# A change to a kernel

A Trainium2 kernel in raw Bass. Each change is traced through the code before it is run; then its result is given, and at the end why.

## The inputs

From the reference program:

~~~python
kernel_name = 'mk_adaln_d2_jaxref_r8_a2eda2'
~~~

The reference program's inputs, by name, type and shape:

~~~text
L0_attn_tokens: float32 [32, 256, 128]
L0_attn_norm_w: float32 [128]
L0_attn_Wq: float32 [128, 1024]
L0_attn_Wkv: float32 [128, 1024]
L0_attn_Wout: float32 [512, 128]
L0_attn_q_gamma: float32 [16, 64]
L0_attn_k_gamma: float32 [8, 64]
L0_ffn_gate_w: float32 [16, 128]
L0_ffn_bias_e: float32 [16]
L0_ffn_up_w: float32 [16, 64, 128]
L0_ffn_down_w: float32 [16, 128, 64]
L0_ffn_shared_up: float32 [256, 128]
L0_ffn_shared_down: float32 [128, 256]
L0_c: float32 [32, 128]
L0_wmod: float32 [128, 768]
L1_attn_W_DQ: float32 [128, 32]
L1_attn_W_UQ: float32 [32, 128]
L1_attn_W_QR: float32 [32, 64]
L1_attn_W_DKV: float32 [128, 32]
L1_attn_W_UK: float32 [32, 128]
L1_attn_W_UV: float32 [32, 128]
L1_attn_W_KR: float32 [128, 4]
L1_attn_W_O: float32 [128, 128]
L1_ffn_w1_w: float32 [512, 128]
L1_ffn_w1_s: float32 [512]
L1_ffn_w2_w: float32 [512, 128]
L1_ffn_w2_s: float32 [512]
L1_ffn_h1_w: float32 [512, 512]
L1_ffn_h1_s: float32 [512]
L1_ffn_h2_w: float32 [512, 512]
L1_ffn_h2_s: float32 [512]
L1_ffn_w3_w: float32 [128, 512]
L1_ffn_w3_s: float32 [128]
L1_c: float32 [32, 128]
L1_wmod: float32 [128, 768]
~~~

## The kernel

This version passes the check below. Parts that the changes do not touch are left out, as marked.

~~~python
from contextlib import ExitStack
import numpy as np
import concourse.bass as bass
from concourse import mybir
F32 = mybir.dt.float32
F16 = mybir.dt.float16
I32 = mybir.dt.int32
ALU = mybir.AluOpType
ACT = mybir.ActivationFunctionType
AX = mybir.AxisListType
P = 128
B, N, D = 32, 256, 128
TT = N // P
TILES = B * TT
LN_EPS = 1e-5
QH, KH, DH = 16, 8, 64
G2 = QH // KH
HPG = 4
GROUPS = QH // HPG
QW, KW = QH * DH, KH * DH
# ... lines 21 to 24 left out
NG, EG = 4, 4
TOPG, TOPK, ROUTED = 2, 4, 2.5
H1, DC, DR, LAT = 16, 8, 4, 32
# ... lines 28 to 30 left out
BANK = 512
# ... lines 32 to 38 left out
def tensors(nc, ctx, name, dt=F32, **shapes):
    return {key: ctx.enter_context(nc.sbuf_tensor(f"{name}_{key}", list(shape), dt)) for key, shape in shapes.items()}
X_LOADS = 8
class Core:
    def __init__(self, nc, ctx):
        def sb(name, shape, dt=F32):
            return ctx.enter_context(nc.sbuf_tensor(name, shape, dt))
# ... lines 46 to 54 left out
        self.mod = sb("mod", [P, 2, 6, B])
        self.id32 = sb("id32", [P, P])
# ... lines 57 to 83 left out
    for _ in range(turns):
        pe.transpose(bank[:, 0:P], c.id32[:, :], c.id32[:, :])
ADD_STEPS = 3
def add_to_x(dve, c, s_st, n, tiles, out):
    xt = c.x[:, n * tiles:(n + 1) * tiles, :]
    dve.tensor_tensor(xt, xt, out.rearrange("p (t d) -> p t d", t=tiles), ALU.add).then_inc(s_st, 1)
# ... lines 90 to 102 left out
def setup(nc, c, ins, weights):
    with ExitStack() as ctx:
        def sb(name, shape, dt=F32):
            return ctx.enter_context(nc.sbuf_tensor(name, shape, dt))
        def sem(name):
            return ctx.enter_context(nc.semaphore("su_" + name))
# ... lines 109 to 120 left out
        block = ctx.enter_context(nc.Block())
        @block.sync
        def _(sp):
            for l in range(2):
                sp.dma_start(cin[l][:, :], ins[f"L{l}_c"]).then_inc(s_c[l], 16)
                sp.dma_start(wmod[l][:, :], ins[f"L{l}_wmod"]).then_inc(s_c[l], 16)
            load_x(sp, c, ins, 0)
            attention0_load(sp, weights, ins)
            load_x(sp, c, ins, 1)
        @block.gpsimd
        def _(gp):
            gp.memset(c.id32[:, :], 0.0).then_inc(s_id, 1)
            gp.memset(c.id16[:, :], 0.0).then_inc(s_id, 1)
            gp.wait_ge(s_id, 2)
            for m in (c.id32, c.id16):
                gp.affine_select(out=m[:, :], in_=m[:, :], compare_op=ALU.not_equal, fill=1.0,
                                 base=0, pattern=[[-1, P]], channel_multiplier=1).then_inc(s_id, 1)
        @block.scalar
        def _(act):
            for l in range(2):
                act.wait_ge(s_c[l], 32)
                act.activation(sg[l][:, :], cin[l][:, :], ACT.Exp, scale=-1.0).then_inc(s_exp, 1)
            act.wait_ge(weights.s_loaded, 16 * ATTENTION0_LOADS)
            for key in ("wq", "wkv"):
                act.activation(weights[key][:, :], weights[key][:, :], ACT.Copy, scale=weights["nw"][:, 0:1]).then_inc(s_prep, 1)
        @block.tensor
        def _(pe):
            pe.wait_ge(s_id, 4)
            keep_busy(pe, c, psw, 22)
            pe.wait_ge(s_silu, 2)
            for l in range(2):
                last = pe.transpose(psc[:, l * B:(l + 1) * B], sg[l][:, :], c.id32[0:B, 0:B])
            last.then_inc(s_cT, 1)
            pe.wait_ge(s_cTs, 1)
            for l in range(2):
                pe.wait_ge(s_c[l], 32)
                for j in range(6):
                    last = pe.matmul(psm[:, l, j * B:(j + 1) * B], wmod[l][:, j * D:(j + 1) * D],
                                     cT[:, l, :], start=True, stop=True)
            last.then_inc(s_mod, 1)
            keep_busy(pe, c, psw, 10)
        @block.vector
        def _(dve):
# ... lines 164 to 214 left out
def attention0(nc, c, weights, later, following):
    with ExitStack() as ctx:
        def sb(name, shape, dt=F32):
            return ctx.enter_context(nc.sbuf_tensor(name, shape, dt))
        def sem(name):
            return ctx.enter_context(nc.semaphore('a_' + name))
        wq, wkv, wo, gam, gk = (weights[key] for key in ('wq', 'wkv', 'wo', 'gam', 'gk'))
# ... lines 222 to 225 left out
        LN = MS + TT
# ... lines 227 to 233 left out
        xn, hsq = sb('xn', [P, TT, D]), sb('hsq', [D, N])
        hT = [sb(f'hT{k}', [D, N]) for k in range(2)]
# ... lines 236 to 239 left out
        st, ag = sb('st', [P, 2 * TT, 6]), sb('ag', [P, 2 * TT, 2])
        va = [sb(f'va{k}', [P, TT, KH, VW]) for k in range(2)]
        th = sb('th', [P, SC])
        pr = [sb(f'pr{k}', [P, SC]) for k in range(2)]
        rl = [sb(f'rl{k}', [P, TT, G2]) for k in range(2)]
# ... lines 245 to 253 stand in the diff
        OF_BLOCK = (0, 1, 2, 0, 1, 2)
# ... lines 255 to 257 left out
        s_prep, s_gam, s_ls, s_ln, s_turned, s_taken = (sem(x) for x in ('prep', 'gam', 'ls', 'ln', 'turned', 'taken'))
        s_xn, s_xT, s_hT, s_hsq, s_ms, s_msv = (sem(x) for x in ('xn', 'xT', 'hT', 'hsq', 'ms', 'msv'))
        s_qk, s_sq, s_qg, s_ss, s_f, s_qn, s_hi, s_lo, s_ql = (
            sem(x) for x in ('qk', 'sq', 'qg', 'ss', 'f', 'qn', 'hi', 'lo', 'ql'))
        s_qt, s_qs, s_kt, s_ks = (sem(x) for x in ('qt', 'qs', 'kt', 'ks'))
# ... lines 263 to 278 stand in the diff
                    sp.wait_ge(s_sc, 4 * (n - 1))
                sp.wait_ge(s_ks, 2 * n + 2)
                sp.dma_start(k2[k][0:DH, :, :], k1[k][DH:P, :, :]).then_inc(s_k2, 16)
                sp.dma_start(k2[k][DH:P, :, :], k1[k][0:DH, :, :]).then_inc(s_k2, 16)
                if n == 1:
                    later(sp)
        def pe_transpose_x(pe, n):
# ... lines 286 to 288 left out
            for t in range(TT):
                last = pe.transpose(pW[1][:, t * P:(t + 1) * P], xn[:, t, :], c.id32[:, :])
            last.then_inc(s_xT, 1)
        def pe_mean_square(pe, n):
            pe.wait_ge(s_hsq, n + 1)
            for t in range(TT):
                last = pe.matmul(pW[1][:, t:t + 1], hsq[:, t * P:(t + 1) * P], ones[:, :], start=True, stop=True)
            last.then_inc(s_ms, 1)
        def pe_values(pe, n, t):
# ... lines 298 to 306 left out
            pe.matmul(pW[(2, 0)[t]][:, :], hT[n % 2][:, t * P:(t + 1) * P], wkv[:, KW:2 * KW], start=True, stop=True).then_inc(s_v, 1)
        def pe_project_qk(pe, n, m):
            if m == 0:
                pe.wait_ge(s_hT, n + 1)
# ... lines 311 to 324 left out
            elif m == 4:
                if n:
                    pe.wait_ge(s_qs, 4 * n - 2)
# ... lines 328 to 334 stand in the diff
            w = wkv[:, 0:KW] if b == 2 else wq[:, b * BANK:(b + 1) * BANK]
            pe.matmul(pW[BANK_OF[m]][:, :], hT[n % 2][:, t * P:(t + 1) * P], w, start=True, stop=True).then_inc(s_qk, 1)
        def pe_turn_k(pe, n, t):
            pe.wait_ge(s_lo, 2 * n + t + 1)
            if n >= 2:
                pe.wait_ge(s_at, 2 * n - 3 + t)
# ... lines 341 to 344 left out
            out = pW[1 - t][:, :].bitcast(F16)
# ... lines 346 to 348 left out
        def pe_turn_q(pe, n, i):
# ... lines 350 to 354 left out
                pe.wait_ge(s_qg, 6 * n + 11 + t)
# ... lines 356 to 362 stand in the diff
            last.then_inc(s_qt, 1)
# ... lines 364 to 393 left out
        def pe_heads_back(pe, n, t):
            if t == 0:
# ... lines 396 to 402 left out
                else:
                    pe.wait_ge(s_at, 2 * n - 1)
# ... lines 405 to 408 left out
            else:
                pe.wait_ge(s_at, 2 * n)
            for j in range(KW // P):
                last = pe.transpose(pW[1 - t][:, j * P:(j + 1) * P], as_[:, t, j * P:(j + 1) * P], c.id32[:, :])
            last.then_inc(s_aT, 1)
        def pe_out_project(pe, n):
            pe.wait_ge(s_at, 2 * n + 2)
# ... lines 416 to 418 left out
                pe.wait_ge(s_va, 2 * B - 1)
# ... lines 420 to 429 stand in the diff
                pe.wait_ge(following.s_loaded, 16 * MOE_LOADS)
                pe.wait_ge(s_th, 4 * B)
# ... lines 432 to 443 stand in the diff
                if 0 <= n - 1 < B:
# ... lines 445 to 488 left out
                if 0 <= n - 1 < B:
                    if n == B:
                        pe_turn_following(pe, 6)
                        keep_busy(pe, c, pO[0], 6)
# ... lines 493 to 504 left out
                if 0 <= n + 1 < B:
# ... lines 506 to 511 stand in the diff
                    pe_project_qk(pe, n + 2, 5)
# ... lines 513 to 518 left out
        def dve_ln(dve, n, step):
            if n + 2 >= B:
                return
            if step == 0:
# ... lines 523 to 525 left out
                for t in range(TT):
                    last = dve.bn_stats(st[:, t, :], c.x[:, (n + 2) * TT + t, :])
# ... lines 528 to 542 left out
        def dve_normalise(dve, n):
# ... lines 544 to 548 left out
            for t in range(TT):
                tile = n * TT + t
                scale = c.rs[:, tile:tile + 1] if n < 2 else rr[:, LN + t:LN + t + 1]
# ... lines 552 to 611 left out
        def dve_outputs(dve, n, p):
            dve.wait_ge(s_pv, 8 * n + p + 1)
            o = pO[p % 2][:, 0:TT * G2 * VW].rearrange('p (t g w) -> p t g w', t=TT, w=VW)
            dve.reciprocal(rl[p % 2][:, :, :], o[:, :, :, DH]).then_inc(s_rl, 1)
            dve.wait_ge(s_rl, 8 * n + p + 1)
            if n or p >= 2:
                dve.wait_ge(s_as, 8 * n + p - 1)
            dve.tensor_tensor(on[p % 2][:, :, :, :], o[:, :, :, 0:DH], rl[p % 2][:, :, :].unsqueeze(3).broadcast_to((P, TT, G2, DH)), ALU.mult).then_inc(s_on, 1)
# ... lines 620 to 623 left out
        def dve_take_q(dve, n, i):
            j, t = i // 2, i % 2
            dve.wait_ge(s_qt, 4 * n + i + 1)
            if i == 0 and n >= 2:
# ... lines 628 to 644 stand in the diff
        def _(dve):
            for n in range(-3, B + 1):
# ... lines 647 to 659 left out
                if n == B:
                    dve.wait_ge(s_st, ADD_STEPS * (B - 1))
# ... lines 662 to 702 left out
                    dve_outputs(dve, n, 5)
# ... lines 704 to 718 stand in the diff
            act.wait_ge(s_xT, n + 1)
            if n >= 2:
                act.wait_ge(s_v, 2 * n - 2)
            act.activation(hT[n % 2][:, :], pW[1][:, 0:N], ACT.Identity, scale=c.mod[:, 0, 1, n:n + 1], bias=c.mod[:, 0, 0, n:n + 1]).then_inc(s_hT, 1)
            act.wait_ge(s_hT, n + 1)
            if n >= 1:
                act.wait_ge(s_ms, n)
            act.activation(hsq[:, :], hT[n % 2][:, :], ACT.Square).then_inc(s_hsq, 1)
        def act_square_qk(act, n, m):
            t, b = m // 3, OF_BLOCK[m]
            act.wait_ge(s_qk, 6 * n + m + 1)
            if b == 0 and (n or t):
                act.wait_ge(s_ss, 2 * n + t)
            act.activation(sq[:, b * BANK:(b + 1) * BANK], pW[BANK_OF[m]][:, :], ACT.Square).then_inc(s_sq, 1)
        def act_hi(act, n, u, t):
# ... lines 734 to 740 left out
            act.activation(to[:, t, :, 0:DH], x.rearrange('p (h d) -> p h d', d=DH), ACT.Copy).then_inc(s_hi, 1)
        def act_take_k(act, n, t):
            act.wait_ge(s_kt, 2 * n + t + 1)
# ... lines 744 to 752 stand in the diff
                act.wait_ge(s_pr, 4 * n + g)
            act.activation(th[:, :], pS[:, :], ACT.Tanh, scale=1.0 / SOFTCLAMP).then_inc(s_th, 1)
        def act_exp(act, n, g):
# ... lines 756 to 758 left out
            act.activation(pr[g % 2][:, :], th[:, :], ACT.Exp, scale=SOFTCLAMP * DH ** (-0.5)).then_inc(s_pr, 1)
        def act_take_heads(act, n, t):
            if t == 0 and n >= 1:
                act.wait_ge(s_o, n)
            act.wait_ge(s_aT, 2 * n + t + 1)
            act.activation(at[:, :, t * P:(t + 1) * P], pW[1 - t][:, :].rearrange('p (j i) -> p j i', i=P), ACT.Copy).then_inc(s_at, 1)
        def act_take_following(act, m):
            act.wait_ge(s_turned, m + 1)
            to, cols = moe_turned(following, m)
            act.activation(to, pS[0:to.shape[0], m % 3 * BANK:m % 3 * BANK + cols], ACT.Copy).then_inc(s_taken, 1)
        def act_take_values(act, n, t):
# ... lines 770 to 773 left out
            act.wait_ge(s_v, 2 * n + t + 1)
# ... lines 775 to 781 stand in the diff
                        act_take_following(act, m)
                if 0 <= n + 2 < B:
                    act_modulate(act, n + 2)
# ... lines 785 to 814 left out
                if 0 <= n + 1 < B:
# ... lines 816 to 821 stand in the diff
                    act_tanh(act, n, 3)
# ... lines 823 to 827 left out
        def gp_mask(gp, n, g):
            gp.wait_ge(s_pr, 4 * n + g + 1)
            p = pr[g % 2]
            for part in (p[:, 0:HPG * N].rearrange('p (h i) -> p h i', i=N)[:, :, 0:P], p[:, HPG * N:].rearrange('p (h i) -> p h i', i=P)):
                last = gp.affine_select(out=part, in_=part, compare_op=ALU.is_ge, fill=0.0, base=0, pattern=[[0, HPG], [1, P]], channel_multiplier=-1)
            last.then_inc(s_mk, 1)
        def gp_sum(gp, n, p):
            gp.wait_ge(s_on, 8 * n + p + 1)
            if p == 0 and n >= 1:
                gp.wait_ge(s_aT, 2 * n)
# ... lines 838 to 840 left out
        def _(gp):
# ... lines 842 to 877 left out
def moe_weights(nc, ctx):
    RT, ST = E * EI // P, SI // P
    return Weights(nc, ctx, "b", un=(P, RT + ST, D), dn=(D, (RT + ST) * P), gn=(E, D), bias=(P, E),
                   gT=(D, 32))
# ... lines 882 to 902 left out
    for at in range(0, blocks.shape[1], P):
        last = pe.transpose(bank[:, at:at + P], blocks[:, at:at + P], c.id32[:, :])
# ... lines 905 to 908 left out
def moe(nc, c, weights, ahead, halve, following, products):
    with ExitStack() as ctx:
        def sb(name, shape, dt=F32):
            return ctx.enter_context(nc.sbuf_tensor('b_' + name, shape, dt))
        def sem(name):
            return ctx.enter_context(nc.semaphore('b_' + name))
        S2, SQ = 2, 32
        RUNS = B // S2
# ... lines 917 to 922 left out
        uT, dT, gT, bias = (weights[key] for key in ('un', 'dn', 'gT', 'bias'))
        lt4 = sb('lt4', [P, NG, NG])
        xn = sb('xn', [P, T4, D])
        hT = [sb(f'hT{k}', [D, W]) for k in range(3)]
# ... lines 927 to 932 left out
        m1, m2, m3, gs = (sb(x, [P, T4, NG]) for x in ('m1', 'm2', 'm3', 'gs'))
# ... lines 934 to 940 left out
        og = sb('og', [D, W])
        pX, pR, pD, pB = (ctx.enter_context(nc.psum_tensor('b_p' + x, [P, BANK], F32)) for x in 'XRDB')
        pU = [ctx.enter_context(nc.psum_tensor(f'b_pU{k}', [P, BANK], F32)) for k in range(4)]
        s_k, s_km, s_ln = (sem(x) for x in ('k', 'km', 'ln'))
        s_xn, s_xT, s_hT, s_lg, s_ex, s_rt, s_cT, s_cd = (
            sem(x) for x in ('xn', 'xT', 'hT', 'lg', 'ex', 'rt', 'cT', 'cd'))
        s_cw = [sem(f'cw{k}') for k in range(2)]
        s_up, s_r, s_sq, s_a, s_dn = (sem(x) for x in ('up', 'r', 'sq', 'a', 'dn'))
        s_og, s_oT, s_st = (sem(x) for x in ('og', 'oT', 'st'))
        s_eT, s_gz, s_pz, s_pk, s_pT, s_pd, s_pm = (sem(x) for x in ('eT', 'gz', 'pz', 'pk', 'pT', 'pd', 'pm'))
        block = ctx.enter_context(nc.Block())
        @block.sync
        def _(sp):
# ... lines 954 to 972 left out
        def pe_front(pe, n):
            pe.wait_ge(s_xn, n + 1)
            if n >= 1:
                pe.wait_ge(s_hT, n)
            for t in range(T4):
                last = pe.transpose(pX[:, t * P:(t + 1) * P], xn[:, t, :], c.id32[:, :])
            last.then_inc(s_xT, 1)
# ... lines 980 to 1012 left out
        def _(pe):
# ... lines 1014 to 1121 left out
        def dve_weights(dve, n):
            base = RSTEPS * n
            dve.wait_ge(s_rt, base + 25)
            dve.scalar_tensor_tensor(cw[:, :, :], rep[:, :, 0:E], TAKEN, s[n % 2][:, :, 0:E], ALU.is_equal, ALU.mult).then_inc(s_rt, 1)
            dve.wait_ge(s_rt, base + 26)
            dve.tensor_reduce(tot[:, :], cw[:, :, :], AX.X, ALU.add).then_inc(s_rt, 1)
            dve.wait_ge(s_rt, base + 27)
            dve.tensor_scalar(tot[:, :], tot[:, :], 1e-20, None, ALU.add).then_inc(s_rt, 1)
            dve.wait_ge(s_rt, base + 28)
            dve.reciprocal(tot[:, :], tot[:, :]).then_inc(s_rt, 1)
            dve.wait_ge(s_rt, base + 29)
            dve.scalar_tensor_tensor(cwp[:, :, 0:E], cw[:, :, :], ROUTED, tot[:, :].unsqueeze(2).broadcast_to((P, T4, E)), ALU.mult, ALU.mult).then_inc(s_rt, 1)
            dve.wait_ge(s_rt, base + 30)
            if n >= 1:
                dve.wait_ge(s_cd, 16 * T4 * n)
            dve.transpose(cwT[:, :, :].rearrange('p t r -> p (t r)'), cwp[:, :, :].rearrange('p t e -> p (t e)')).then_inc(s_cT, 1)
# ... lines 1138 to 1144 left out
        def dve_add(dve, n):
            dve.wait_ge(s_oT, n + 1)
            add_to_x(dve, c, s_st, n, T4, pB[:, :])
        def dve_measure(dve, n, step):
            measure(dve, c, s_st, n, T4, step)
        @block.vector
        def _(dve):
            dve.wait_ge(weights.s_loaded, 16 * MOE_LOADS)
            dve.wait_ge(s_km, 4)
            for n in range(-2, RUNS + 1):
                if 0 <= n - 1 < RUNS:
                    dve_weigh(dve, n - 1, 9)
# ... lines 1157 to 1163 stand in the diff
                    dve_normalise(dve, 1)
                elif n == -1:
# ... lines 1166 to 1171 stand in the diff
                    dve_weigh(dve, n, 4)
                if 0 <= n - 1 < RUNS:
                    dve_add(dve, n - 1)
# ... lines 1175 to 1178 left out
                if 0 <= n - 1 < RUNS:
                    dve_measure(dve, n - 1, 1)
# ... lines 1181 to 1197 left out
        def act_modulate(act, n):
            if n >= 3:
                act.wait_ge(s_up, IT * (n - 2))
            act.wait_ge(s_xT, n + 1)
            for m in range(S2):
                last = act.activation(hT[n % 3][:, m * N:(m + 1) * N], pX[:, m * N:(m + 1) * N], ACT.Identity, scale=c.mod[:, 0, 4, n * S2 + m:n * S2 + m + 1], bias=c.mod[:, 0, 3, n * S2 + m:n * S2 + m + 1])
            last.then_inc(s_hT, 1)
# ... lines 1205 to 1226 left out
        def act_gate(act, n):
            if n >= 1:
                act.wait_ge(s_oT, n)
            act.wait_ge(s_dn, IT * (n + 1))
            for m in range(S2):
                last = act.activation(og[:, m * N:(m + 1) * N], pD[:, m * N:(m + 1) * N], ACT.Copy, scale=c.mod[:, 0, 5, n * S2 + m:n * S2 + m + 1])
            last.then_inc(s_og, 1)
        @block.scalar
        def _(act):
# ... lines 1236 to 1276 left out
        def _(gp):
            gp.memset(gT[:, E:], 0.0).then_inc(s_gz, 1)
            gp.memset(products['wq'][:, :, :], 0.0).then_inc(s_pz, 1)
            gp.memset(products['wk'][:, :, :], 0.0).then_inc(s_pz, 1)
            gp.memset(lt4[:, :, :], 1.0).then_inc(s_k, 1)
            gp.wait_ge(s_k, 1)
            gp.affine_select(out=lt4[:, :, :], in_=lt4[:, :, :], compare_op=ALU.is_gt, fill=0.0, base=0, pattern=[[1, NG], [-1, NG]], channel_multiplier=0).then_inc(s_km, 1)
            gp.memset(sc[:, :, E:ROW], HIGH).then_inc(s_km, 1)
            gp.memset(rank[:, :, NG:NG + 1], 0.0).then_inc(s_km, 1)
            gp.memset(cwp[:, :, E:], 0.0).then_inc(s_km, 1)
            gp.wait_ge(following.s_loaded, 16 * ATTENTION1_LOADS)
            gp.wait_ge(s_pz, 2)
            attention1_spread(gp, following, products)
# ... lines 1290 to 1303 left out
def attention1_weights(nc, ctx):
    HD = H1 * DC
    return Weights(nc, ctx, "c", dq=(D, LAT), dkv=(D, LAT), up=(LAT, 3 * HD + H1 * DR), kr=(D, DR), wo=(HD, D),
                   tab=(P, 2 * N))
def attention1_load(sp, w, ins):
    HD = H1 * DC
# ... lines 1310 to 1322 left out
        last = pe.transpose(bank[0:LAT, j * P:(j + 1) * P], w[key][:, :], c.id32[:, :])
# ... lines 1324 to 1326 left out
def attention1_multiply(pe, w, products, bank):
    HD = H1 * DC
    for j, (a, cols) in enumerate(((0, HD), (1, HD), (1, HD), (0, H1 * DR))):
        last = pe.matmul(bank[:, j * HD:j * HD + cols], products["dT"][:, a, :], w["up"][:, j * HD:j * HD + cols], start=True, stop=True)
    return last
def attention1_take(act, products, bank):
    HD = H1 * DC
    wv = products["wv"]
    wq, wk = (products[key][:, :, :].rearrange("p (g s) w -> p s g w", s=HPG) for key in ("wq", "wk"))
    act.activation(wv[:, :], bank[:, 2 * HD:3 * HD], ACT.Copy)
    for s in range(HPG):
# ... lines 1338 to 1341 left out
        for b in range(4):
            act.activation(wq[:, s, :, DC + b:DC + 4 * DR:4], turned, ACT.Copy)
def attention1_spread(gp, w, products):
    for j in range(DR // 2):
        for e in range(2):
            at = DC + 8 * j + e
            gp.tensor_copy(products["wk"][:, :, at:at + 7:2], w["kr"][:, 2 * j + e:2 * j + e + 1].unsqueeze(1).broadcast_to((P, H1, 4)))
def attention1(nc, c, weights, products, following):
    with ExitStack() as ctx:
        def sb(name, shape, dt=F32):
            return ctx.enter_context(nc.sbuf_tensor('c_' + name, shape, dt))
        def sem(name):
            return ctx.enter_context(nc.semaphore('c_' + name))
        HD = H1 * DC
        VW = 32
        groups = H1 // HPG
        lim = float(CLIP / np.sqrt(np.float32(DQ)))
# ... lines 1359 to 1365 stand in the diff
        vu = [sb(f'vu{k}', [P, groups, N]) for k in range(2)]
# ... lines 1367 to 1405 stand in the diff
            if n or g:
# ... lines 1407 to 1416 left out
        def pe_weighted_values(pe, n, half):
# ... lines 1418 to 1421 left out
            for j in range(2):
                g = 2 * half + j
                pe.wait_ge(s_mk, 4 * n + g + 1)
                for keys in range(TT):
                    for hh in range(HPG):
                        last = pe.matmul(pC[hh * VW:(hh + 1) * VW, j * N + keys * P:(j + 1) * N], va[n % 3][:, keys, hh * groups + g, :],
                                         pr[g][:, hh, keys * N:keys * N + N - keys * P], start=keys == 0, stop=keys == TT - 1,
                                         skip_group_check=True)
# ... lines 1430 to 1449 stand in the diff
                if 0 <= n < B:
# ... lines 1451 to 1456 left out
                    pe_values(pe, n + 1)
                if 0 <= n < B:
# ... lines 1459 to 1466 stand in the diff
                    pe_scores(pe, n, 2)
# ... lines 1468 to 1472 left out
                if 0 <= n < B:
                    pe_scores(pe, n, 3)
# ... lines 1475 to 1482 stand in the diff
        def dve_front(dve, n):
            if n >= 1:
                dve.wait_ge(s_xT, n)
            for t in range(TT):
                last = normalise(dve, c, xn[:, t, :], n * TT + t)
            last.then_inc(s_xn, 1)
        def dve_take_heads(dve, n, g):
            dve.wait_ge(s_qk, 4 * n + g + 1)
            if n >= 1:
                dve.wait_ge(s_sc, 4 * n - 4 + g + 1)
            dve.tensor_tensor(qk[:, g, :], (pA, pB)[g % 2][:, :], tab[:, :], ALU.mult).then_inc(s_ev, 1)
# ... lines 1494 to 1497 left out
        def dve_turn_values(dve, n, half):
            dve.wait_ge(s_vu, 2 * n + half + 1)
            if n >= 1:
                dve.wait_ge(s_nm, n)
            these = slice(2 * half, 2 * half + 2)
            dve.transpose(vT[:, these, :, :].rearrange('p g j w -> p (g j w)'), vu[n % 2][:, these, :].rearrange('p g i -> p (g i)')).then_inc(s_vT, 1)
        def dve_reciprocals(dve, n):
            dve.wait_ge(s_vT, 2 * n + 2)
            if n >= 1:
                dve.wait_ge(s_nm, n)
            dve.reciprocal(rl[:, :, :], vT[:, :, :, DC]).then_inc(s_rl, 1)
        def dve_divide(dve, n):
            dve.wait_ge(s_rl, n + 1)
            if n >= 1:
                dve.wait_ge(s_at, n)
            dve.tensor_tensor(an[:, :, :, :].rearrange('p j g d -> p g j d'), vT[:, :, :, 0:DC],
                              rl[:, :, :].unsqueeze(3).broadcast_to((P, groups, N // SQ, DC)), ALU.mult).then_inc(s_nm, 1)
        def dve_turn_back(dve, n):
            dve.wait_ge(s_nm, n + 1)
# ... lines 1517 to 1525 stand in the diff
            dve.wait_ge(s_turned, m + 1)
            to = mlp_turned(following, m)
            dve.tensor_copy(to, pS[:, m % HPG, :].bitcast(F16)[:, 0:to.shape[1]]).then_inc(s_taken, 1)
        @block.vector
        def _(dve):
            for n in range(-2, B + 2):
# ... lines 1532 to 1547 left out
                    dve_take_following(dve, 4)
# ... lines 1549 to 1555 stand in the diff
                    dve_take_heads(dve, n + 1, 1)
                if 0 <= n - 2 < B:
                    dve_measure(dve, n - 2, 1)
# ... lines 1559 to 1566 left out
                if 0 <= n - 2 < B:
                    dve_measure(dve, n - 2, 2)
# ... lines 1569 to 1574 left out
                if n == B + 1:
                    dve.wait_ge(s_st, ADD_STEPS * (B - 1))
                    ln_scales(dve, c, s_ln, LN_STEPS, slice(0, TILES - TT))
# ... lines 1578 to 1586 stand in the diff
                act.wait_ge(s_pv, 2 * n - 2 + g // 2 + 1)
            act.activation(pr[g][:, :, :], pS[:, :, 0:N + P], ACT.Exp, scale=float(1.0 / np.sqrt(np.float32(DQ)))).then_inc(s_ex, 1)
        def act_take_values(act, n, half):
            act.wait_ge(s_pv, 2 * n + half + 1)
            if n >= 2:
                act.wait_ge(s_vT, 2 * n - 3 + half)
            act.activation(vu[n % 2][:, 2 * half:2 * half + 2, :].rearrange('p g i -> p (g i)'), pC[:, :], ACT.Copy).then_inc(s_vu, 1)
        def act_place_values(act, n):
# ... lines 1595 to 1597 left out
            if n >= 3:
# ... lines 1599 to 1622 stand in the diff
                    act_exp(act, n, 2)
                    act_exp(act, n, 3)
                    act_take_values(act, n, 0)
        def gp_mask(gp, n, g):
            gp.wait_ge(s_cl, 4 * n + g + 1)
            for at_ in (0, N):
                part = pr[g][:, :, at_:at_ + P]
                last = gp.affine_select(out=part, in_=part, compare_op=ALU.is_ge, fill=0.0, base=0, pattern=[[0, HPG], [1, P]], channel_multiplier=-1)
            last.then_inc(s_mk, 1)
        @block.gpsimd
        def _(gp):
            for k in range(3):
# ... lines 1635 to 1643 stand in the diff
def mlp_weights(nc, ctx):
    HT = HID // P
    w = Weights(nc, ctx, "d", w1=(P, HT, D), w2=(P, HT, D), h1=(P, HT, HID), h2=(P, HT, HID), w3=(P, HID),
                w1s=(P, HT), w2s=(P, HT), h1s=(P, HT), h2s=(P, HT), w3s=(D, 1))
    w.tensors.update(tensors(nc, ctx, "d", F16, w116=(P, HT, D), w216=(P, HT, D), h116=(P, HT, HID), h216=(P, HT, HID),
# ... lines 1649 to 1657 left out
def mlp_halve(act, w, m, s_halved):
    if m == 0:
        act.wait_ge(w.s_loaded, 16 * MLP_LOADS)
    if m < 8:
        key, o = ("h1", "h2")[m // 4], m % 4
        act.activation(w[key + "16"][:, o, :], w[key][:, o, :], ACT.Copy).then_inc(s_halved, 1)
# ... lines 1664 to 1676 left out
    for k, block in enumerate(blocks):
        last = pe.transpose(bank[:, k * P:(k + 1) * P], block, c.id16[:, :])
# ... lines 1679 to 1683 left out
def mlp(nc, c, weights, out):
    with ExitStack() as ctx:
        def sb(name, shape, dt=F32):
            return ctx.enter_context(nc.sbuf_tensor('d_' + name, shape, dt))
        def sem(name):
            return ctx.enter_context(nc.semaphore('d_' + name))
        S2 = 2
        RUNS = B // S2
# ... lines 1692 to 1700 left out
        xn, hf = (sb('xn', [P, T4, D]), sb('hf', [D, W]))
# ... lines 1702 to 1705 left out
        og = sb('og', [D, W])
        pH = [ctx.enter_context(nc.psum_tensor(f'd_pH{k}', [P, BANK], F32)) for k in range(HT)]
        pA, pB, pD, pX = (ctx.enter_context(nc.psum_tensor('d_p' + x, [P, BANK], F32)) for x in 'ABDX')
        s_c, s_cs, s_ln = (sem(x) for x in ('c', 'cs', 'ln'))
        s_xn, s_xT, s_hf, s_hh, s_hx = (sem(x) for x in ('xn', 'xT', 'hf', 'hh', 'hx'))
        s_in, s_ib, s_th, s_gf, s_uf, s_uh, s_a1 = (sem(x) for x in ('in', 'ib', 'th', 'gf', 'uf', 'uh', 'a1'))
        s_m2, s_g2, s_h2, s_a2, s_m3, s_g3, s_h3, s_a3 = (sem(x) for x in ('m2', 'g2', 'h2', 'a2', 'm3', 'g3', 'h3', 'a3'))
        s_o, s_og, s_oT, s_st, s_out = (sem(x) for x in ('o', 'og', 'oT', 'st', 'out'))
        block = ctx.enter_context(nc.Block())
        out_dram = out.rearrange('b (t p) d -> p (b t) d', p=P)
        @block.sync
        def _(sp):
            for n in range(RUNS):
                sp.wait_ge(s_st, n + 1)
                sp.dma_start(out_dram[:, n * T4:(n + 1) * T4, :], c.x[:, n * T4:(n + 1) * T4, :]).then_inc(s_out, 16)
            sp.wait_ge(s_out, 16 * RUNS)
        def pe_front(pe, n):
            pe.wait_ge(s_xn, n + 1)
            if n >= 3:
                pe.wait_ge(s_st, n - 2)
            for t in range(T4):
                last = pe.transpose(pX[:, t * P:(t + 1) * P], xn[:, t, :], c.id32[:, :])
            last.then_inc(s_xT, 1)
# ... lines 1729 to 1770 left out
        def _(pe):
# ... lines 1772 to 1847 left out
        def dve_add(dve, n):
            dve.wait_ge(s_oT, n + 1)
            xt = c.x[:, n * T4:(n + 1) * T4, :]
            dve.tensor_tensor(xt, xt, pX[:, :].rearrange('p (t d) -> p t d', t=T4), ALU.add).then_inc(s_st, 1)
# ... lines 1852 to 1856 left out
        def _(dve):
# ... lines 1858 to 1901 left out
        def act_modulate(act, n):
            if n >= 1:
                act.wait_ge(s_hh, n)
            if n >= 1:
                act.wait_ge(s_hx, n)
            act.wait_ge(s_xT, n + 1)
            for m in range(S2):
                last = act.activation(hf[:, m * N:(m + 1) * N], pX[:, m * N:(m + 1) * N], ACT.Identity, scale=c.mod[:, 1, 4, n * S2 + m:n * S2 + m + 1], bias=c.mod[:, 1, 3, n * S2 + m:n * S2 + m + 1])
            last.then_inc(s_hf, 1)
        def act_gate(act, n):
            if n >= 1:
                act.wait_ge(s_oT, n)
            act.wait_ge(s_o, n + 1)
            for m in range(S2):
                last = act.activation(og[:, m * N:(m + 1) * N], pD[:, m * N:(m + 1) * N], ACT.Copy, scale=gate[:, n * S2 + m:n * S2 + m + 1])
            last.then_inc(s_og, 1)
# ... lines 1918 to 1952 left out
        def _(act):
# ... lines 1954 to 2020 left out
~~~

## The check

Each version is built for the chip and then run in the instruction-level simulator with its race detector on. The run must end, and the outputs must be finite and agree with the reference within bounds. A version can fail by a data race, a semaphore race, a deadlock, NaN or inf, wrong values, a read of memory that it has not written, or a refusal by the build. The simulator fills memory that was never written with NaN and refuses most reads of bytes that still belong to an earlier tile. The race detector takes semaphore waits and drains, with what follows from them, as order. Queue order serves between TensorE's matmuls and transposes, except in the row-tile case below; on another engine it does not order a compute instruction's write after an earlier compute instruction's read, whatever the distance. It also counts as data races, when nothing orders them, two engines on one PSUM bank and 32-partition quadrant, reads included; two matmuls from different row tiles of one tiling mode into one bank and quadrant; and two Pool instructions in which different Q7 cores both read or both write the same 16 partitions, the cores being counted from each operand's start partition. A wait on an engine's compute instruction covers its earlier compute instructions. Most reads of SBUF or PSUM bytes last written under another tensor's name are refused, padding included.

## Change 1, to the kernel above

~~~diff
--- before.py
+++ after.py
@@ -245,9 +245,7 @@
         on = [sb(f'on{k}', [P, TT, G2, DH]) for k in range(2)]
         as_ = sb('as', [P, TT, KW])
         at = sb('at', [P, KW // P, N])
-        og = sb('og', [P, TT, D])
-        gates, gb = sb('gates', [B, D]), sb('gb', [P, B, D])
-        by_sample = nc.dram_tensor('a_by_sample', (B, D), F32, kind='Internal').ap()
+        og = sb('og', [D, N])
         pS = ctx.enter_context(nc.psum_tensor('a_pS', [P, 3 * BANK], F32))
         pO = [ctx.enter_context(nc.psum_tensor(f'a_pO{k}', [P, BANK], F32)) for k in range(2)]
         pW = [ctx.enter_context(nc.psum_tensor(f'a_pW{k}', [P, BANK], F32)) for k in range(3)]
@@ -263,16 +261,10 @@
         s_k2, s_v, s_va = (sem(x) for x in ('k2', 'v', 'va'))
         s_sc, s_th, s_pr, s_mk, s_pv, s_rl, s_on, s_as = (
             sem(x) for x in ('sc', 'th', 'pr', 'mk', 'pv', 'rl', 'on', 'as'))
-        s_aT, s_at, s_o, s_og, s_st = (sem(x) for x in ('aT', 'at', 'o', 'og', 'st'))
-        s_gT, s_gs, s_gd, s_gb = (sem(x) for x in ('gT', 'gs', 'gd', 'gb'))
+        s_aT, s_at, s_o, s_og, s_oT, s_st = (sem(x) for x in ('aT', 'at', 'o', 'og', 'oT', 'st'))
         block = ctx.enter_context(nc.Block())
         @block.sync
         def _(sp):
-            sp.wait_ge(s_gs, 1)
-            sp.dma_start(by_sample, gates[:, :]).then_inc(s_gd, 16)
-            sp.wait_ge(s_gd, 16)
-            sp.dma_start(gb[:, :, :].rearrange('p b d -> p (b d)'),
-                         by_sample.rearrange('b d -> (b d)').partition_broadcast(P)).then_inc(s_gb, 16)
             for n in range(B):
                 k = n % 2
                 if n >= 2:
@@ -328,7 +320,7 @@
                 else:
                     pe.wait_ge(s_qg, 1)
             elif n >= 3:
-                pe.wait_ge(s_og, n - 2)
+                pe.wait_ge(s_st, ADD_STEPS * (n - 3) + 1)
             else:
                 pe.wait_ge(s_qg, 6 * n + 3)
             t, b = m // 3, OF_BLOCK[m]
@@ -356,7 +348,7 @@
             elif t == 0:
                 pe.wait_ge(s_qs, 4 * n + 2)
             else:
-                pe.wait_ge(s_og, n - 1)
+                pe.wait_ge(s_st, ADD_STEPS * (n - 2) + 1)
             out = pW[QT_BANK[i]][:, :].bitcast(F16)
             for h in range(KH):
                 last = pe.transpose(out[:, h * P:(h + 1) * P], qp[:, t, j * KH + h, :], c.id16[:, :])
@@ -420,10 +412,9 @@
             elif n + 2 == B:
                 pe.wait_ge(s_qs, 4 * B)
             else:
-                pe.wait_ge(s_og, n)
-            for t in range(TT):
-                for j in range(KW // P):
-                    last = pe.matmul(pW[2][:, t * P:(t + 1) * P], at[:, j, t * P:(t + 1) * P], wo[:, j, :], start=j == 0, stop=j == KW // P - 1)
+                pe.wait_ge(s_st, ADD_STEPS * (n - 1) + 1)
+            for j in range(KW // P):
+                last = pe.matmul(pW[2][:, 0:N], wo[:, j, :], at[:, j, :], start=j == 0, stop=j == KW // P - 1)
             last.then_inc(s_o, 1)
         def pe_turn_following(pe, m):
             if m == 0:
@@ -432,12 +423,14 @@
             if m >= 3:
                 pe.wait_ge(s_taken, m - 2)
             moe_turn(pe, c, following, m, pS[:, m % 3 * BANK:(m % 3 + 1) * BANK]).then_inc(s_turned, 1)
-        def pe_turn_gates(pe):
-            pe.transpose(pO[1][0:B, 0:D], c.mod[:, 0, 2, :], c.id32[:, :]).then_inc(s_gT, 1)
+        def pe_out_back(pe, n):
+            pe.wait_ge(s_og, n + 1)
+            for t in range(TT):
+                last = pe.transpose(pW[2][:, t * P:(t + 1) * P], og[:, t * P:(t + 1) * P], c.id32[:, :])
+            last.then_inc(s_oT, 1)
         @block.tensor
         def _(pe):
             pe.wait_ge(s_prep, 3)
-            pe_turn_gates(pe)
             for n in range(-3, B + 1):
                 if 0 <= n < B:
                     pe_scores(pe, n, 0)
@@ -506,6 +499,8 @@
                     pe_turn_q(pe, n + 1, 1)
                 if 0 <= n < B:
                     pe_weighted_values(pe, n, 5)
+                if 0 <= n - 1 < B:
+                    pe_out_back(pe, n - 1)
                 if 0 <= n + 2 < B:
                     pe_project_qk(pe, n + 2, 3)
                     pe_project_qk(pe, n + 2, 4)
@@ -628,17 +623,9 @@
                 dve.wait_ge(s_sc, 4 * n - 4)
             out = qs[n % 2][:, j * KH:(j + 1) * KH, t * P:(t + 1) * P]
             dve.tensor_copy(out, pW[QT_BANK[i]][:, :].bitcast(F16).rearrange('p (h i) -> p h i', i=P)).then_inc(s_qs, 1)
-        def dve_gate(dve, n):
-            dve.wait_ge(s_o, n + 1)
-            if n == 0:
-                dve.wait_ge(s_gb, 16)
-            else:
-                dve.wait_ge(s_st, ADD_STEPS * (n - 1) + 1)
-            dve.tensor_tensor(og[:, :, :], pW[2][:, 0:N].rearrange('p (t d) -> p t d', t=TT),
-                              gb[:, n, :].unsqueeze(1).broadcast_to((P, TT, D)), ALU.mult).then_inc(s_og, 1)
         def dve_add(dve, n):
-            dve.wait_ge(s_og, n + 1)
-            add_to_x(dve, c, s_st, n, TT, og[:, :, :].rearrange('p t d -> p (t d)'))
+            dve.wait_ge(s_oT, n + 1)
+            add_to_x(dve, c, s_st, n, TT, pW[2][:, 0:N])
         def dve_measure(dve, n, step):
             measure(dve, c, s_st, n, TT, step)
         @block.vector
@@ -704,15 +691,14 @@
                 if 0 <= n + 3 < B:
                     dve_normalise(dve, n + 3)
                 if 0 <= n - 1 < B:
-                    dve_gate(dve, n - 1)
+                    dve_add(dve, n - 1)
                 if 0 <= n + 2 < B:
                     dve_gain(dve, n + 2, 3)
                 if 0 <= n - 1 < B:
-                    dve_add(dve, n - 1)
+                    dve_measure(dve, n - 1, 1)
                 if 0 <= n + 2 < B:
                     dve_gain(dve, n + 2, 4)
                 if 0 <= n - 1 < B:
-                    dve_measure(dve, n - 1, 1)
                     dve_measure(dve, n - 1, 2)
             dve.wait_ge(s_st, ADD_STEPS * B)
         def act_modulate(act, n):
@@ -744,9 +730,11 @@
             if t == 0 and n >= 2:
                 act.wait_ge(s_sc, 4 * n - 4)
             act.activation(k1[n % 2][:, :, t * P:(t + 1) * P], pW[1 - t][:, :].bitcast(F16).rearrange('p (h i) -> p h i', i=P), ACT.Copy).then_inc(s_ks, 1)
-        def act_take_gates(act):
-            act.wait_ge(s_gT, 1)
-            act.activation(gates[:, :], pO[1][0:B, 0:D], ACT.Copy).then_inc(s_gs, 1)
+        def act_gate(act, n):
+            act.wait_ge(s_o, n + 1)
+            if n >= 1:
+                act.wait_ge(s_oT, n)
+            act.activation(og[:, :], pW[2][:, 0:N], ACT.Copy, scale=c.mod[:, 0, 2, n:n + 1]).then_inc(s_og, 1)
         def act_tanh(act, n, g):
             act.wait_ge(s_sc, 4 * n + g + 1)
             if n or g:
@@ -775,7 +763,6 @@
             act.activation(va[n % 2][:, t, :, 0:DH], pW[(2, 0)[t]][:, :].rearrange('p (h d) -> p h d', d=DH), ACT.Copy, scale=rr[:, MS + t:MS + t + 1]).then_inc(s_va, 1)
         @block.scalar
         def _(act):
-            act_take_gates(act)
             for n in range(-3, B + 1):
                 if n == B:
                     for m in range(3):
@@ -816,6 +803,8 @@
                     act_hi(act, n + 1, 1, 1)
                     act_take_k(act, n + 1, 0)
                     act_take_k(act, n + 1, 1)
+                if 0 <= n - 1 < B:
+                    act_gate(act, n - 1)
                 if n == B:
                     act_take_following(act, 6)
                 if 0 <= n < B:
@@ -1157,7 +1146,7 @@
                 if n == RUNS:
                     dve.wait_ge(s_st, ADD_STEPS * (RUNS - 1))
                     ln_scales(dve, c, s_ln, LN_STEPS, slice(0, TILES - T4))
-                if 0 <= n + 1 < RUNS:
+                if n < 1 and n + 1 >= 0:
                     dve_weights(dve, n + 1)
                 if n == -2:
                     dve_normalise(dve, 0)
@@ -1166,6 +1155,8 @@
                     dve_normalise(dve, 2)
                 elif 1 <= n < RUNS - 2:
                     dve_normalise(dve, n + 2)
+                if 1 <= n and n + 1 < RUNS:
+                    dve_weights(dve, n + 1)
                 if 0 <= n < RUNS:
                     dve_weigh(dve, n, 2)
                     dve_weigh(dve, n, 3)
@@ -1359,7 +1350,7 @@
         most, least = (float(np.float32(np.exp(lim))), float(np.float32(np.exp(-lim))))
         wo, tab = weights['wo'], weights['tab']
         wq, wk, wv = (products[key] for key in ('wq', 'wk', 'wv'))
-        xn, hT = sb('xn', [P, TT, D]), sb('hT', [D, N])
+        xn, hT = sb('xn', [P, TT, D]), [sb(f'hT{k}', [D, N]) for k in range(2)]
         qk = sb('qk', [P, groups, 2 * N])
         va = [sb(f'va{k}', [P, TT, H1, VW]) for k in range(3)]
         pr = [sb(f'pr{g}', [P, HPG, N + P]) for g in range(groups)]
@@ -1367,39 +1358,52 @@
         SQ = 32
         vT = sb('vT', [P, groups, N // SQ, VW])
         rl = sb('rl', [P, groups, N // SQ])
-        an, at, og = sb('an', [P, N // SQ, groups, DC]), sb('at', [HD, N]), sb('og', [D, N])
+        an, at, og = sb('an', [P, N // SQ, groups, DC]), sb('at', [HD, N]), sb('og', [P, TT, D])
+        gates, gb = sb('gates', [B, D]), sb('gb', [P, B, D])
+        by_sample = nc.dram_tensor('c_by_sample', (B, D), F32, kind='Internal').ap()
         pS = ctx.enter_context(nc.psum_tensor('c_pS', [P, HPG, BANK], F32))
         pA, pB, pC, pD = (ctx.enter_context(nc.psum_tensor('c_p' + x, [P, BANK], F32)) for x in 'ABCD')
         s_turned, s_taken, s_z, s_ln = (sem(x) for x in ('turned', 'taken', 'z', 'ln'))
         s_xn, s_xT, s_hT, s_qk, s_ev, s_v, s_va = (sem(x) for x in ('xn', 'xT', 'hT', 'qk', 'ev', 'v', 'va'))
         s_sc, s_ex, s_cl, s_mk, s_pv, s_vu = (sem(x) for x in ('sc', 'ex', 'cl', 'mk', 'pv', 'vu'))
-        s_vT, s_rl, s_nm, s_at, s_o, s_og, s_oT, s_st = (
-            sem(x) for x in ('vT', 'rl', 'nm', 'at', 'o', 'og', 'oT', 'st'))
+        s_vT, s_rl, s_nm, s_at, s_o, s_og, s_st = (sem(x) for x in ('vT', 'rl', 'nm', 'at', 'o', 'og', 'st'))
+        s_gT, s_gs, s_gd, s_gb = (sem(x) for x in ('gT', 'gs', 'gd', 'gb'))
         block = ctx.enter_context(nc.Block())
+        @block.sync
+        def _(sp):
+            sp.wait_ge(s_gs, 1)
+            sp.dma_start(by_sample, gates[:, :]).then_inc(s_gd, 16)
+            sp.wait_ge(s_gd, 16)
+            sp.dma_start(gb[:, :, :].rearrange('p b d -> p (b d)'),
+                         by_sample.rearrange('b d -> (b d)').partition_broadcast(P)).then_inc(s_gb, 16)
         def pe_front(pe, n):
             pe.wait_ge(s_xn, n + 1)
             if n >= 1:
-                pe.wait_ge(s_ev, 4 * n - 1)
+                pe.wait_ge(s_ev, 4 * (n - 1) + 1)
             for t in range(TT):
                 last = pe.transpose(pA[:, t * P:(t + 1) * P], xn[:, t, :], c.id32[:, :])
             last.then_inc(s_xT, 1)
         def pe_project(pe, n, g):
             if g == 0:
                 pe.wait_ge(s_hT, n + 1)
+                if n >= 1:
+                    pe.wait_ge(s_ev, 4 * n - 1)
             elif g == 1:
                 pe.wait_ge(s_va, n + 1)
             else:
                 pe.wait_ge(s_ev, 4 * n + g - 1)
+                if g == 2 and n + 1 < B:
+                    pe.wait_ge(s_hT, n + 2)
             bank = (pA, pB)[g % 2]
             for j, w in enumerate((wq, wk)):
                 last = pe.matmul(bank[:, j * N:(j + 1) * N], w[:, g * HPG:(g + 1) * HPG, :].rearrange('p h w -> p (h w)'),
-                                 hT[:, :], start=True, stop=True)
+                                 hT[n % 2][:, :], start=True, stop=True)
             last.then_inc(s_qk, 1)
         def pe_values(pe, n):
             if n >= 1:
                 pe.wait_ge(s_ev, 4 * n)
             for t in range(TT):
-                last = pe.matmul(pB[:, t * HD:(t + 1) * HD], hT[:, t * P:(t + 1) * P], wv[:, :], start=True, stop=True)
+                last = pe.matmul(pB[:, t * HD:(t + 1) * HD], hT[n % 2][:, t * P:(t + 1) * P], wv[:, :], start=True, stop=True)
             last.then_inc(s_v, 1)
         def pe_scores(pe, n, g):
             pe.wait_ge(s_ev, 4 * n + g + 1)
@@ -1430,20 +1434,20 @@
             last.then_inc(s_pv, 1)
         def pe_out_project(pe, n):
             pe.wait_ge(s_at, n + 1)
-            pe.matmul(pD[:, N:2 * N], wo[:, :], at[:, :], start=True, stop=True).then_inc(s_o, 1)
-        def pe_out_back(pe, n):
-            pe.wait_ge(s_og, n + 1)
-            if n >= 1:
-                pe.wait_ge(s_st, ADD_STEPS * (n - 1) + 1)
+            if n >= 1:
+                pe.wait_ge(s_og, n)
             for t in range(TT):
-                last = pe.transpose(pD[:, t * P:(t + 1) * P], og[:, t * P:(t + 1) * P], c.id32[:, :])
-            last.then_inc(s_oT, 1)
+                last = pe.matmul(pD[:, t * P:(t + 1) * P], at[:, t * P:(t + 1) * P], wo[:, :], start=True, stop=True)
+            last.then_inc(s_o, 1)
+        def pe_turn_gates(pe):
+            pe.transpose(pC[0:B, 0:D], c.mod[:, 1, 2, :], c.id32[:, :]).then_inc(s_gT, 1)
         def pe_turn_following(pe, m):
             if m >= HPG:
                 pe.wait_ge(s_taken, m - HPG + 1)
             mlp_turn(pe, c, following, m, pS[:, m % HPG, :].bitcast(F16)).then_inc(s_turned, 1)
         @block.tensor
         def _(pe):
+            pe_turn_gates(pe)
             for m in range(2):
                 pe_turn_following(pe, m)
             for n in range(-2, B + 2):
@@ -1459,8 +1463,8 @@
                     pe_scores(pe, n, 1)
                 if 0 <= n - 1 < B:
                     pe_weighted_values(pe, n - 1, 1)
-                if 0 <= n - 2 < B:
-                    pe_out_back(pe, n - 2)
+                if 0 <= n + 2 < B:
+                    pe_front(pe, n + 2)
                 if n == -1:
                     pe_turn_following(pe, 4)
                 if 0 <= n < B:
@@ -1475,8 +1479,6 @@
                     pe_weighted_values(pe, n, 0)
                 if 0 <= n + 1 < B:
                     pe_project(pe, n + 1, 3)
-                if 0 <= n + 2 < B:
-                    pe_front(pe, n + 2)
                 if n == -2:
                     for m in range(2, 4):
                         pe_turn_following(pe, m)
@@ -1517,9 +1519,19 @@
             if n >= 1:
                 dve.wait_ge(s_o, n)
             dve.transpose(at[:, :], an[:, :, :, :].rearrange('p j g d -> p (j g d)')).then_inc(s_at, 1)
-        def dve_add(dve, n):
-            dve.wait_ge(s_oT, n + 1)
-            add_to_x(dve, c, s_st, n, TT, pD[:, 0:N])
+        def dve_gate(dve, n):
+            dve.wait_ge(s_o, n + 1)
+            if n == 0:
+                dve.wait_ge(s_gb, 16)
+            else:
+                dve.wait_ge(s_st, ADD_STEPS * (n - 1) + 1)
+            dve.tensor_tensor(og[:, :, :], pD[:, 0:N].rearrange('p (t d) -> p t d', t=TT),
+                              gb[:, n, :].unsqueeze(1).broadcast_to((P, TT, D)), ALU.mult).then_inc(s_og, 1)
+        def gp_add(gp, n):
+            gp.wait_ge(s_og, n + 1)
+            if n >= 1:
+                gp.wait_ge(s_st, ADD_STEPS * n)
+            add_to_x(gp, c, s_st, n, TT, og[:, :, :].rearrange('p t d -> p (t d)'))
         def dve_measure(dve, n, step):
             measure(dve, c, s_st, n, TT, step)
         def dve_take_following(dve, m):
@@ -1549,7 +1561,7 @@
                 if 0 <= n < B:
                     dve_clip(dve, n, 1)
                 if 0 <= n - 2 < B:
-                    dve_add(dve, n - 2)
+                    dve_gate(dve, n - 2)
                 if 0 <= n - 1 < B:
                     dve_turn_values(dve, n - 1, 1)
                 if 0 <= n + 1 < B:
@@ -1578,9 +1590,9 @@
             dve.wait_ge(s_st, ADD_STEPS * B)
         def act_modulate(act, n):
             act.wait_ge(s_xT, n + 1)
-            if n >= 1:
-                act.wait_ge(s_qk, 4 * n)
-            act.activation(hT[:, :], pA[:, 0:N], ACT.Identity, scale=c.mod[:, 1, 1, n:n + 1], bias=c.mod[:, 1, 0, n:n + 1]).then_inc(s_hT, 1)
+            if n >= 2:
+                act.wait_ge(s_qk, 4 * (n - 1))
+            act.activation(hT[n % 2][:, :], pA[:, 0:N], ACT.Identity, scale=c.mod[:, 1, 1, n:n + 1], bias=c.mod[:, 1, 0, n:n + 1]).then_inc(s_hT, 1)
         def act_exp(act, n, g):
             act.wait_ge(s_sc, 4 * n + g + 1)
             if n >= 1:
@@ -1599,24 +1611,21 @@
                 act.wait_ge(s_pv, 2 * n - 4)
             act.activation(va[n % 3][:, :, :, 0:DC].rearrange('p t h d -> p (t h) d'),
                            pB[:, 0:TT * HD].rearrange('p (a d) -> p a d', d=DC), ACT.Copy).then_inc(s_va, 1)
-        def act_gate(act, n):
-            act.wait_ge(s_o, n + 1)
-            if n >= 1:
-                act.wait_ge(s_oT, n)
-            act.activation(og[:, :], pD[:, N:2 * N], ACT.Copy, scale=c.mod[:, 1, 2, n:n + 1]).then_inc(s_og, 1)
+        def act_take_gates(act):
+            act.wait_ge(s_gT, 1)
+            act.activation(gates[:, :], pC[0:B, 0:D], ACT.Copy).then_inc(s_gs, 1)
         @block.scalar
         def _(act):
+            act_take_gates(act)
             for n in range(-2, B + 2):
-                if 0 <= n + 1 < B:
-                    act_modulate(act, n + 1)
                 if 0 <= n < B:
                     act_exp(act, n, 0)
-                if 0 <= n - 2 < B:
-                    act_gate(act, n - 2)
                 if 0 <= n + 1 < B:
                     act_place_values(act, n + 1)
                 if 0 <= n < B:
                     act_exp(act, n, 1)
+                if 0 <= n + 2 < B:
+                    act_modulate(act, n + 2)
                 if 0 <= n - 1 < B:
                     act_take_values(act, n - 1, 1)
                 if 0 <= n < B:
@@ -1635,9 +1644,12 @@
                 gp.memset(va[k][:, :, :, DC + 1:], 0.0)
                 last = gp.memset(va[k][:, :, :, DC:DC + 1], 1.0)
             last.then_inc(s_z, 1)
-            for n in range(B):
+            for n in range(B + 2):
                 for g in range(groups):
-                    gp_mask(gp, n, g)
+                    if n < B:
+                        gp_mask(gp, n, g)
+                    if g == 0 and n >= 2:
+                        gp_add(gp, n - 2)
 MLP_LOADS = 10
 MLP_HALVES = 11
 MLP_TURNS = 6
~~~

### Trace

1. The hunks in order.
- attention0 tensors: og becomes [D, N]; gates, gb and by_sample go. Semaphores: s_oT in, s_gT/s_gs/s_gd/s_gb out, with their SP DMAs.
- `pe_project_qk`, `pe_turn_q`, `pe_out_project`: s_og waits become s_st waits. The product is now [D, N] in pW[2]. `pe_out_back` is new and `pe_turn_gates` goes.
- DVE: `dve_gate` goes, and `dve_add` reads pW[2] after s_oT. ACT: `act_gate` in, `act_take_gates` out.
- moe: `dve_weights(n+1)` moves behind `dve_normalise(n+2)` for n >= 1.
- attention1: hT has two buffers; og is [P, TT, D]; gates, gb, DRAM and SP DMAs arrive. `pe_front` moves earlier, project waits change, pD holds tokens, `dve_gate` is new, the add goes to Pool, and `act_modulate(n+2)` moves.

2. attention0 product. `matmul(pW[2][:, 0:N], wo[:, j, :], at[:, j, :])` gives wo.T @ at, [D, N], 256 columns in one bank. One group has start at j = 0 and three accumulating matmuls. `act_gate` scales partition d by c.mod[d, 0, 2, n], the gate for feature d. `pe_out_back` turns each [D, P] block to [P, D], which matches x. Values agree.

3. pW[2] hand-over. out_project(k) incs s_o to k+1; act_gate(k) waits it, reads pW[2], incs s_og; out_back(k) waits s_og k+1 and overwrites pW[2]; dve_add(k) waits s_oT k+1 and incs s_st to 3k+1. og reuse: act_gate(k) waits s_oT k. Next writer, project_qk(k+3, 5): `ADD_STEPS * (n - 3) + 1` = 3k+1, the add itself. Last out_project, 31: 3·30+1 = 91, add(30). All match.

4. Does any PE wait for add(n-1) come before out_back(n-1) in iteration n? `pe_turn_q(n+1, 1)` is issued before it. The s_st wait is the final `else`, behind a branch on `s_qg 6n+11+t` and `elif t == 0` waiting s_qs 4n+2. Since 4n+2 counts takes 0 and 1 of the same n, those arms can only serve i = 2 and 3. The else is i = 3 of the last sample, waiting 3(B-3)+1. The s_qg arm asks for gain(n+1, 5), so i = 3 lies after project 5, which follows out_back. For i = 1 the bank is that of m = 4, because project m = 4 waits s_qs 4n-2, which is take 1 of n-1. That is not pW[2]. The opening lines of `pe_turn_q` are left out, but these counts fix the order: no cycle.

5. DVE side of iteration n: add(n-1) precedes gain(n+2, 3), and PE issues out_back before project 3. ACT's gate(n-1) comes after take_k(n+1, 1). At n = B, pe_turn_following(6) precedes the product and does not need ACT's take 6. Measures keep their s_st order, only spread between gains.

6. moe guard: `n < 1 and n + 1 >= 0` gives n = -1, 0; the other gives 1..RUNS-2. Each run's weights occur exactly once. normalise(n+2) needs xn free through front(n+1), whose xn dates from the earlier iteration. It does not need weights(n+1). Whether some left-out wait relied on s_xn covering the weights cannot be read; the printed weights carry their own s_rt and s_cT order.

7. attention1 gates. The transpose of c.mod[:, 1, 2, :], [128, 32], goes to pC[0:32, 0:128]; ACT copies it; SP stores, waits 16, and broadcasts 4096 floats. gb[:, n, :] is therefore gate n along d. pC's next writer is weighted_values(0, 0), which waits s_mk 1, hence clip, hence exp(0, 0), which follows take_gates on ACT. The Trainium skill (DMA page) asks for the full 16 before a dependent DMA; `sp.wait_ge(s_gd, 16)` gives it. Gate 0 waits s_gb 16.

8. attention1 product: at[:, t] as lhsT [HD, P] and wo [HD, D] give [P, D] per t, in disjoint columns of pD with complete groups. No sum is open for the second start to harm. out_project(n) waits s_og n, so gate(n-1) has read pD. DVE takes one PSUM and one SBUF input, legal.

9. Pool add. og and x are SBUF, so Pool may touch them (the Trainium skill, GPSIMD reference, bars only PSUM). gp_add(k) waits s_og k+1 and s_st 3k, then raises s_st to 3k+1. Could DVE and Pool increments meet one wait? Pool at 3k waits for measure 2 of k-1, and measure 1 needs the add. The chain is serial provided `measure`, whose body is left out, waits its predecessor; the DVE-only version needed that wait too. gate(k) overwrites og after 3(k-1)+1, add(k-1). front(k)'s read of x precedes gate(k) on DVE, so s_og covers that write after read.

10. Pool cycle: iteration n does mask(n, 0), add(n-2), mask(n, 1). DVE issues clip(n, 0), clip(n, 1), gate(n-2), then measure(n-2, 1) later. Neither clip needs mask(n, 1). At n = 32, 33 only adds 30 and 31 remain; the final DVE wait is 96 = 3·32. It ends.

11. pA and hT. front(n+2) waits s_ev 4(n+1)+1, head 0 of n+1 taken, so project(n+1, 0) is drained. modulate(n+2) writes hT[n % 2] after s_qk 4(n+1), all projections of n, with values(n) earlier on PE. project(n+1, 2) waits s_hT n+3, so pA has been read. At n = -1: front(1) waits s_ev 1, modulate(1) writes hT[1] with no older reader, and project(0, 2) waits s_hT 2. At n+1 = B-1 the extra wait drops, as no front follows. project(n, 0) waits s_ev 4n-1, head 2 of n-1: right.

12. Deadlock through the moved front? Projects 1 and 2 must follow values(n+1) through s_va, so they lie after front. ACT order exp 0, place_values, exp 1, modulate(n+2) needs only scores 0 and 1, values and front. DVE's call of `dve_front(n+2)` is left out. A cycle would need it after take_heads(n+1, 1); room before clip(n, 1) exists, and nothing printed puts it late.

13. Space: attention1 gains gb 16 KiB, gates 0.5 KiB, hT 1 KiB, while attention0 sheds 16.5 KiB. The printed attention1 tensors are far smaller than the roughly 208 KiB partition, though the full total cannot be formed.

14. No fault is found. The riskiest new access is front(n+2) writing pA between project 0 and project 2, closed by `wait_ge(s_ev, 4 * (n - 1) + 1)` and `wait_ge(s_hT, n + 2)`. What remains is a hang if dve_front sits late, or an order in moe that the weights lost. The forecast is a pass.

Verdict before the run: it passes the check (chance of passing: 82 in 100).

### Result

The version passed the check.

## Why change 1 passed

A near version failed with a data race:

~~~text
PsumBankConflict: PSUM bank conflict (core 0): PE WRITE(c_pA) and the earlier DVE READ(c_pA) both use PSUM bank 4, partitions 0-31, and nothing orders them: the earlier instruction is DVE instruction #2676 and engine PE is only synchronized with DVE instructions through #2675.
Prior Instruction I-22089 : DVE TensorTensor wait:S[c_sc]>=3 out=[dt.float32@c_qk_set+1024:[[2048, 128], [1, 512]]] in=[dt.float32@c_pA_set:[[512, 128], [1, 512]], dt.float32@c_tab_set:[[512, 128], [1, 512]]] op=AluOpType.mult  update:S[c_ev]++1
[cut]
~~~

From that version to this one:

~~~diff
--- before.py
+++ after.py
@@ -1387,4 +1387,6 @@
             if g == 0:
                 pe.wait_ge(s_hT, n + 1)
+                if n >= 1:
+                    pe.wait_ge(s_ev, 4 * n - 1)
             elif g == 1:
                 pe.wait_ge(s_va, n + 1)
~~~

In attention1, pA is written by `pe_front` and by projections 0 and 2, and DVE reads it in `dve_take_heads`. Before the change, `pe_front(n)` waited `s_ev` 4n-1. `project(n, 0)` comes later on the same engine, so that wait covered it too.

The change moves the front ahead of `project(n-1, 2)` and lowers its wait to `4 * (n - 1) + 1`. The front's wait then covers only head 0 of sample n-1, while `project(n-1, 2)` still fills pA afterwards. `project(n, 0)` therefore needs its own `pe.wait_ge(s_ev, 4 * n - 1)`.

The near version lacks only that wait. Its message shows a DVE multiply from c_pA waiting `c_sc` >= 3. With `4 * n - 4 + g + 1` that is n = 1, g = 2, whose increment brings `s_ev` to 7. The PE instruction is not printed. It is likely `project(2, 0)`, the next writer of pA, and the restored wait there is 4·2-1 = 7. `project(1, 3)` had waited only for 6, `dve_take_heads(1, 1)`, which does not cover this read; which instruction #2675 is, is not printed.

The deciding rule is in the message and in the Trainium skill's PSUM page: two engines on one bank and quadrant must be ordered. On a chip the unordered pair can raise a collision; not run there.

The trace in hindsight. The forecast was right. Step 11 decided it: it recounts front, modulate and the projections, and closes `project(n, 0)` with "s_ev 4n-1, head 2 of n-1". Step 12 places projects 1 and 2 behind the front "through s_va"; that wait alone puts them only behind `pe_values`, and the adjacent printed calls put the front next. Steps 4, 6, 9 and 12 leaned on left-out lines: the opening of `pe_turn_q`, moe waits, the body of `measure` and the call of `dve_front`. The pass settles, for the simulator, the doubts about a hang and moe order. Step 14 named the front's and s_hT waits as closing the riskiest access, while the near run shows the project 0 wait also carries weight.

To carry over. When a PE write to a shared PSUM bank moves ahead of another writer of that bank and its wait is loosened, recount every later writer that relied on the old wait, through its place behind it on PE or through a chain, and check that waits or drains, with what follows from them, still order it after the last reader.
